# A change to a kernel

A Trainium2 kernel in raw Bass. Each change is traced through the code before it is run; then its result is given, and at the end why.

## The inputs

From the reference program:

~~~python
kernel_name = 'mk_conv_preact_d2_conv_nchw32_r4_d6d470'
~~~

The reference program's inputs, by name, type and shape:

~~~text
x: float32 [8, 32, 64, 64]
L0_conv_W_ih_f: float32 [64, 32]
L0_conv_W_hh_f: float32 [64, 16]
L0_conv_b_ih_f: float32 [64]
L0_conv_b_hh_f: float32 [64]
L0_conv_W_ih_b: float32 [64, 32]
L0_conv_W_hh_b: float32 [64, 16]
L0_conv_b_ih_b: float32 [64]
L0_conv_b_hh_b: float32 [64]
L0_conv_W_lin: float32 [32, 32]
L0_conv_b_lin: float32 [32]
L1_conv_conv_w: float32 [32, 32, 3, 3]
L1_conv_conv_b: float32 [32]
L1_conv_offx_dw_w: float32 [32, 1, 3, 3]
L1_conv_offx_dw_b: float32 [32]
L1_conv_offx_bn_g: float32 [32]
L1_conv_offx_bn_b: float32 [32]
L1_conv_offx_pw_w: float32 [9, 32, 1, 1]
L1_conv_offx_pw_b: float32 [9]
L1_conv_offy_dw_w: float32 [32, 1, 3, 3]
L1_conv_offy_dw_b: float32 [32]
L1_conv_offy_bn_g: float32 [32]
L1_conv_offy_bn_b: float32 [32]
L1_conv_offy_pw_w: float32 [9, 32, 1, 1]
L1_conv_offy_pw_b: float32 [9]
L1_conv_dscx_w: float32 [32, 32, 9]
L1_conv_dscy_w: float32 [32, 32, 9]
L1_conv_fus_w: float32 [32, 96, 1, 1]
L1_conv_fus_bn_g: float32 [32]
L1_conv_fus_bn_b: float32 [32]
~~~

## The kernel

This version passes the check below. Parts that the changes do not touch are left out, as marked.

~~~python
import concourse.bass as bass
from concourse import mybir
from contextlib import ExitStack
F32 = mybir.dt.float32
BF16 = mybir.dt.bfloat16
P = 128
Q = 4
C = 32
S = 64
PIX = S * S
L = 2 * PIX
HID = 16
K = 9
SEQ = 2 * S
ROWS = 8
CH = ROWS * S
NCH = L // CH
PAD = S + 2
PARTS = 3
# ... lines 20 to 34 stand in the diff
    ds = bass.ds
    ctx = ExitStack()
    with ctx:
        def sb(name, shape, dt=F32):
            return ctx.enter_context(nc.sbuf_tensor(name, shape, dt))
        def sem(name):
            return ctx.enter_context(nc.semaphore(name))
        xs = sb("xs", [P, L])
        img = sb("img", [P, 2 * PAD * PAD])
        seq = sb("seq", [P, (S + 1) * SEQ])
        wide = sb("wide", [P, 2 * L])
        offs = sb("offs", [P, 2 * L], BF16)
        wc = sb("wc", [P, 2, K * C])
        vecs = sb("vecs", [P, NVEC])
# ... lines 49 to 60 stand in the diff
        acc = seq[:, 0:L]
        accv = acc.rearrange("p (b h w) -> p b h w", b=2, h=S)
        o = 0
        def region(n):
            nonlocal o
            o += n
            return wide[:, o - n:o]
        wx_s = region(2 * 4 * P).rearrange("p (d g m) -> p d g m", d=2, g=4)
        whh_s = region(4 * P).rearrange("p (g m) -> p g m", g=4)
        wlin_s = region(2 * P).rearrange("p (d m) -> p d m", d=2)
        gb_f = region(2 * P)[0:12, :].rearrange("p (a m) -> p a m", a=2)
        gb_r = region(P)[0:12, :]
        gb_1 = region(P // 2)[0:12, :].bitcast(BF16)
        gb_2 = region(P // 2)[0:12, :].bitcast(BF16)
        gb_b = region(P // 2)[0:12, :].bitcast(BF16)
        gi_b = region(CH // 2)[0:12, :].bitcast(BF16)
        gc = region(2 * P)
        sif = region(2 * P)
        prod = region(2 * P)
        so = region(P)
        tc_ = region(P)
        dsc_s = region(2 * K * P)[0:C, :].rearrange("p (a k m) -> p a k m", a=2, k=K)
        f23_s = region(3 * C)[0:C, :].rearrange("p (a m) -> p a m", a=3)
        assert o <= 2 * L
        h_x = wide[:, 0:L]
        h_y = wide[:, L:2 * L]
        hxv = h_x.rearrange("p (b h w) -> p b h w", b=2, h=S)
# ... lines 88 to 98 stand in the diff
        of = offs[:, :].bitcast(F32)
# ... lines 100 to 108 stand in the diff
        xg_ready = sem("xg_ready"); gb_ready = sem("gb_ready")
        gif_ready = sem("gif_ready"); o_ready = sem("o_ready"); sif_ready = sem("sif_ready")
        prod_ready = sem("prod_ready"); c_ready = sem("c_ready"); tc_ready = sem("tc_ready")
        h_ready = sem("h_ready"); lin_ready = sem("lin_ready"); x1_ready = sem("x1_ready")
        fuse_mm = sem("fuse_mm"); zeroed = sem("zeroed"); fuse_ev = sem("fuse_ev"); pool_chain = sem("pool_chain")
# ... lines 114 to 136 stand in the diff
            for q in range(Q):
                for b in range(2):
                    sp.dma_start(xv[C * q:C * q + C, b], x[2 * q + b]).then_inc(x_in, 16)
# ... lines 140 to 148 stand in the diff
                for q in range(Q):
                    sp.dma_start(out[2 * q + b, :, h0:h0 + 16, :],
                                 fin.rearrange("p (b h w) -> p b h w", b=2, h=S)[C * q:C * q + C, b, h0:h0 + 16]
                                 ).then_inc(stored, 16)
            sp.wait_ge(stored, 16 * 8 * Q)
        @block.gpsimd
        def _(pool):
            chain = [0]
            def step(ins):
# ... lines 158 to 180 stand in the diff
                    s_ = slice(C * q, C * q + C)
                    w3 = wc[s_, a, :].rearrange("p (k o) -> p k o", k=K)
                    nc.gpsimd.tensor_copy(wm[s_, a, q, 0:P].rearrange("p (k o) -> p k o", k=4), w3[:, 0:8:2, :])
                    nc.gpsimd.tensor_copy(wm[s_, a, q, P:2 * P].rearrange("p (k o) -> p k o", k=4), w3[:, 1:8:2, :])
# ... lines 185 to 214 stand in the diff
            act.wait_ge(fuse_mm, 3)
# ... lines 216 to 222 stand in the diff
            norm_sqrt(GN1, 2)
            def gates(s, par, wait):
                act.wait_ge(gif_ready, wait)
                nc.scalar.activation(sif, ps[2 * par][:, P:3 * P], ACT.Sigmoid)
                nc.scalar.activation(gc[:, 0:P], ps[2 * par][:, 0:P], ACT.Tanh).then_inc(sif_ready, 1)
                act.wait_ge(o_ready, wait)
                nc.scalar.activation(so, ps[2 * par + 1][:, 0:P], ACT.Sigmoid)
                act.wait_ge(c_ready, wait)
                nc.scalar.activation(tc_, gc[:, P:2 * P], ACT.Tanh).then_inc(tc_ready, 1)
            with act.Fori(0, S // 2) as it:
                for par in range(2):
                    gates(None, par, it * 2 + (par + 1))
            norm_sqrt(GN2, 2)
            nc.scalar.nop().then_inc(conv_ev, 2)
            with act.Fori(0, NCH // 2) as it:
                for par in range(2):
# ... lines 239 to 244 stand in the diff
                for n in range(4):
# ... lines 246 to 268 stand in the diff
                v = ds(c * (L // 8), L // 8)
                nc.scalar.activation(fin[:, v], acc[:, v], ACT.Relu, bias=coef[:, BNF, 1, 0:1],
                                     scale=coef[:, BNF, 0, 0:1]).then_inc(fin_relu, 1)
        @block.vector
        def _(dve):
            chain = [0]
            def step(ins):
                chain[0] += 1
                ins.then_inc(link, 1)
                dve.wait_ge(link, chain[0])
            def norm(i, n, eps, gamma, beta):
                v = nc.vector
                m, var = mv[:, 0:n, 0], mv[:, 0:n, 1]
                t = [nt[:, j, 0:n] for j in range(8)]
                sc, sh = coef[:, i, 0, 0:n], coef[:, i, 1, 0:n]
                gm, gv = ps[NORM_BANK][:, 0:n], ps[NORM_BANK][:, 8:8 + n]
# ... lines 285 to 288 left out
                step(v.tensor_tensor(t[1], t[1], t[1], ALU.mult))
                v.tensor_tensor(t[1], t[1], var, ALU.add).then_inc(dev_in, 1)
                dve.wait_ge(var_out, i + 1)
                v.tensor_scalar(t[2], gv, float(eps), None, ALU.add).then_inc(sqrt_in, 1)
# ... lines 293 to 307 left out
            def stats_of(src, b):
                for r in range(NCH // 2):
                    n = b * (NCH // 2) + r
                    last = nc.vector.bn_stats(stats[:, n, :], src(b, r))
                return last
            def aggregate(n):
                for j in range(n):
                    k = NCH // n
                    last = nc.vector.bn_aggr(mv[:, j, :], stats[:, j * k:(j + 1) * k, :])
                step(last)
            flat = lambda t: (lambda b, r: t[:, b * PIX + r * CH:b * PIX + (r + 1) * CH])
            dve.wait_ge(x_in, 16 * 2 * Q)
# ... lines 320 to 324 left out
            for b in range(2):
                nc.vector.tensor_scalar(xg[:, b], xv[:, b], coef[:, GN1, 0, b:b + 1], coef[:, GN1, 1, b:b + 1],
                                        ALU.mult, ALU.add).then_inc(xg_ready, 1)
            dve.wait_ge(lstm_in, 16 * 5)
# ... lines 329 to 332 left out
            nc.vector.scalar_tensor_tensor(gb_b, gb_2, vecs[0:12, V_G2:V_G2 + 1], gb_r,
                                           ALU.mult, ALU.add).then_inc(gb_ready, 1)
            dve.wait_ge(zeroed, 1)
            nc.vector.nop().then_inc(h_ready, 1)
            with dve.Fori(0, S) as s_:
                dve.wait_ge(sif_ready, s_ + 1)
                nc.vector.tensor_tensor(prod, sif, gc, ALU.mult).then_inc(prod_ready, 1)
                dve.wait_ge(prod_ready, s_ + 1)
                nc.vector.tensor_tensor(gc[:, P:2 * P], prod[:, 0:P], prod[:, P:2 * P], ALU.add).then_inc(c_ready, 1)
                dve.wait_ge(tc_ready, s_ + 1)
                nc.vector.tensor_tensor(seq[:, ds((s_ + 1) * SEQ, SEQ)], so, tc_, ALU.mult).then_inc(h_ready, 1)
            nc.vector.nop().then_inc(x1_ready, 4)
            with dve.Fori(0, NCH // 2) as it:
                for par in range(2):
                    dve.wait_ge(lin_ready, it * 2 + (par + 1))
                    for b in range(2):
                        xr = xv[:, b, ds(it * 8 + 4 * par, 4), :]
                        nc.vector.scalar_tensor_tensor(
                            xr, ps[4 + par][:, :].rearrange("p (f b t) -> p b f t", f=4, b=2)[:, b],
                            vecs[:, V_BLIN:V_BLIN + 1], xr, ALU.add, ALU.add).then_inc(x1_ready, 1)
            dve.wait_ge(x1_ready, 4 + 2 * NCH)
# ... lines 354 to 358 left out
            for b in range(2):
                nc.vector.tensor_scalar(pad[:, b, 1:1 + S, 1:1 + S], xv[:, b], coef[:, GN2, 0, b:b + 1],
                                        coef[:, GN2, 1, b:b + 1], ALU.mult, ALU.add).then_inc(pad_ready, 1)
            dve.wait_ge(pad_ready, 2)
            for a in range(2):
                for t in range(9):
                    for b in range(2):
                        src = pad_rows(b, 0, t // 3, t % 3, S)
                        w = vecs[:, V_DW + 9 * a + t:V_DW + 9 * a + t + 1]
                        if t == 0:
                            ins = nc.vector.tensor_scalar(hv[a][:, b], src, w, vecs[:, V_DWB + a:V_DWB + a + 1],
                                                          ALU.mult, ALU.add)
                        else:
                            dve.wait_ge(dw_done, 18 * a + 2 * t + b - 1)
                            ins = nc.vector.scalar_tensor_tensor(hv[a][:, b], src, w, hv[a][:, b], ALU.mult, ALU.add)
                        ins.then_inc(dw_done, 1)
                dve.wait_ge(dw_done, 18 * (a + 1))
                h = (h_x, h_y)[a]
                stats_of(flat(h), 0)
# ... lines 378 to 430 stand in the diff
                    def chunk(r, rprev, ahead):
                        hats(r, g0, 0)
                        if ahead:
                            gather(a, b, rprev, 1, r * 2 + 2 * g0)
# ... lines 435 to 443 stand in the diff
            gather(1, 1, 7, 1, 2 * 2 * NCH)
            dve.wait_ge(out_read, 2 + 2 * 2 * NCH)
            stats_of(flat(acc), 0)
            step(stats_of(flat(acc), 1))
            aggregate(1)
            norm(BNF, 1, BN_EPS, vecs[:, V_FG:V_FG + 1], vecs[:, V_FB:V_FB + 1])
            for c in range(8):
                v = ds(c * (L // 8), L // 8)
                dve.wait_ge(fin_relu, c + 1)
                nc.vector.tensor_tensor(fin[:, v], fin[:, v], xs[:, v], ALU.add).then_inc(fin_ready, 1)
        @block.tensor
        def _(pe):
            mm = nc.tensor.matmul
            def norm_mm(i, n):
                m = avgs[:, 0 if i <= GN2 else 1, :]
                pe.wait_ge(mean_in, i + 1)
                mm(ps[NORM_BANK][:, 0:n], m, nt[:, 0, 0:n], start=True, stop=True).then_inc(mean_out, 1)
                pe.wait_ge(dev_in, i + 1)
                mm(ps[NORM_BANK][:, 8:8 + n], m, nt[:, 1, 0:n], start=True, stop=True).then_inc(var_out, 1)
            pe.wait_ge(conv_in, 16 * 6)
            for a in range(2):
                for k in range(K):
                    last = mm(ps[a][:, k * C:(k + 1) * C], dsc_s[:, a, k, :], f23_s[:, a, :], start=(k == 0), stop=(k == K - 1))
                last.then_inc(fuse_mm, 1)
            for t in range(9):
                last = mm(ps[2 + t // 4][:, (t % 4) * P:(t % 4 + 1) * P], cw_s[:, t, :], fus_s, start=(t % 4 == 0), stop=(t % 4 == 3 or t == 8))
            pe.wait_ge(misc_in, 32)
            mm(ps[5][:, 0:1], fus_s, vecs[:, V_CONVB:V_CONVB + 1], start=True, stop=True).then_inc(fuse_mm, 1)
# ... lines 472 to 479 left out
            def gates_h(col, par, count):
                pe.wait_ge(h_ready, count)
                for g in range(4):
                    last = mm(ps[2 * par + g // 3][:, (g % 3) * P:(g % 3 + 1) * P], whh_s[:, g, :], seq[:, col],
                              start=False, stop=(g >= 2))
                    if g == 2:
                        last.then_inc(gif_ready, 1)
                last.then_inc(o_ready, 1)
            pe.wait_ge(lstm_in, 16 * 5)
            pe.wait_ge(gb_ready, 1)
            pe.wait_ge(xg_ready, 2)
            pe.wait_ge(fuse_ev, 3)
            gates_x(0, S - 1, 0)
            with pe.Fori(0, S // 2 - 1) as it:
                for par in range(2):
                    gates_h(ds(it * (2 * SEQ) + par * SEQ, SEQ), par, it * 2 + (par + 1))
                    gates_x(ds(it * 2 + (par + 1), 1), ds(it * -2 + (S - 2 - par), 1), 1 - par)
            gates_h(ds((S - 2) * SEQ, SEQ), 0, S - 1)
            gates_x(S - 1, 0, 1)
            gates_h(ds((S - 1) * SEQ, SEQ), 1, S)
            pe.wait_ge(h_ready, S + 1)
            with pe.Fori(0, NCH // 2) as it:
                for par in range(2):
                    pe.wait_ge(x1_ready, it * 4 + (2 * par + 2))
                    mm(ps[4 + par][:, :], wlin_s[:, 0, :], seq[:, ds(it * (8 * SEQ) + (4 * par + 1) * SEQ, 4 * SEQ)],
                       start=True, stop=False)
                    for i in range(4):
                        last = mm(ps[4 + par][:, i * SEQ:(i + 1) * SEQ], wlin_s[:, 1, :],
                                  seq[:, ds(it * (-8 * SEQ) + (S - 4 * par - i) * SEQ, SEQ)], start=False, stop=(i == 3))
# ... lines 509 to 617 stand in the diff
    wx = np.zeros((P, 2, 4, P), f)
    whh = np.zeros((P, 4, P), f)
    wlin = np.zeros((P, 2, P), f)
    gb = np.zeros((12, 2, P), f)
    for q in range(Q):
        for d, n in enumerate("fb"):
            col = slice(q * 32 + d * HID, q * 32 + (d + 1) * HID)
            wih, wh = g[f"L0_conv_W_ih_{n}"], g[f"L0_conv_W_hh_{n}"]
            for j, t in enumerate(order):
                wx[q * 32:(q + 1) * 32, d, j, col] = wih[t * HID:(t + 1) * HID].T
                whh[col, j, col] = wh[t * HID:(t + 1) * HID].T
                for p in range(PARTS):
                    gb[4 * p + j, 0, col] = g[f"L0_conv_b_ih_{n}"][t * HID:(t + 1) * HID]
                    gb[4 * p + j, 1, col] = g[f"L0_conv_b_hh_{n}"][t * HID:(t + 1) * HID]
            wlin[col, d, q * 32:(q + 1) * 32] = g["L0_conv_W_lin"][:, d * HID:(d + 1) * HID].T
    gi = np.zeros((12, CH), f)
    for p in range(PARTS):
        for j in range(4):
            gi[4 * p + j, j * P:(j + 1) * P] = 1
    cw = np.zeros((P, K, P), f)
    fus = np.zeros((P, P), f)
    fw = g["L1_conv_fus_w"][:, :, 0, 0]
    for q in range(Q):
        s = slice(q * 32, (q + 1) * 32)
        for t in range(9):
            cw[s, t, s] = g["L1_conv_conv_w"][:, :, t // 3, t % 3]
        fus[s, s] = fw[:, 0:32].T
    f23 = np.zeros((C, 3, C), f)
    f23[:, 0] = fw[:, 32:64].T
    f23[:, 1] = fw[:, 64:96].T
    dsc = np.zeros((C, 2, K, P), f)
    pw = np.zeros((P, 2, NROW), f)
    vec = np.zeros((P, NVEC), f)
    for a, n in enumerate("xy"):
        w = g[f"L1_conv_dsc{n}_w"]
        pww, pwb = g[f"L1_conv_off{n}_pw_w"][:, :, 0, 0], g[f"L1_conv_off{n}_pw_b"]
        for q in range(Q):
            s = slice(q * 32, (q + 1) * 32)
            for k in range(K):
                dsc[:, a, k, s] = w[:, :, k]
            for p in range(PARTS):
                r = p * NOFF + q * K
                pw[s, a, r:r + K] = pww.T
                vec[r:r + K, V_PWB + a] = pwb
            vec[s, V_DWB + a] = g[f"L1_conv_off{n}_dw_b"]
            vec[s, V_BNG + a] = g[f"L1_conv_off{n}_bn_g"]
            vec[s, V_BNB + a] = g[f"L1_conv_off{n}_bn_b"]
            vec[s, V_DW + 9 * a:V_DW + 9 * a + 9] = g[f"L1_conv_off{n}_dw_w"].reshape(C, 9)
        vec[ONE_ROW, V_PWB + a] = 1
    for q in range(Q):
        s = slice(q * 32, (q + 1) * 32)
        vec[s, V_BLIN] = g["L0_conv_b_lin"]
# ... lines 670 to 677 stand in the diff
    avg = np.zeros((P, 2, P), f)
    avg[:, 0] = 0.5 * (ch[:, None] // 2 == ch[None] // 2)
    avg[:, 1] = 0.25 * (ch[:, None] % C == ch[None] % C)
    sel = np.zeros((NROW, NSEL, P), f)
    for n in range(NSEL):
        for e in range(2):
            q, k = (n // 4, 2 * (n % 4) + e) if n < 4 * Q else (2 * (n - 4 * Q) + e, 8)
            for p in range(PARTS):
# ... lines 686 to 695 stand in the diff
    from concourse import mybir as _mybir
    from concourse.bass_utils import run_bass_kernel_spmd as _run
    nc = _bacc.Bacc("TRN2", target_bir_lowering=False, num_devices=1)
    arrays, args = {}, {}
    for name, a in layout(inputs).items():
        a = _np.ascontiguousarray(a)
        arrays[f"in_{name}_dram"] = a
        args[name] = nc.dram_tensor(f"in_{name}_dram", a.shape, _mybir.dt.from_np(a.dtype), kind="ExternalInput").ap()
    args["fus"] = (args["fus"], args.pop("f23"))
    out = nc.dram_tensor("out_0_dram", (2 * Q, C, S, S), _mybir.dt.float32, kind="ExternalOutput").ap()
    build(nc, out=out, **args)
    r = _run(nc, [arrays], core_ids=[0])
    return r.results[0]["out_0_dram"]
~~~

## The check

Each version is built for the chip and then run in the instruction-level simulator with its race detector on. The run must end, and the outputs must be finite and agree with the reference within bounds. A version can fail by a data race, a semaphore race, a deadlock, NaN or inf, wrong values, a read of memory that it has not written, or a refusal by the build. The simulator fills memory that was never written with NaN and refuses most reads of bytes that still belong to an earlier tile.

## Change 1, to the kernel above

~~~diff
--- before.py
+++ after.py
@@ -20,15 +20,17 @@
 NOFF = Q * K
 ONE_ROW = PARTS * NOFF
 NROW = ONE_ROW + 2
+HROWS = ROWS // 2
+SL = HROWS * S
 NSEL = Q * 4 + 2
 GN_EPS = 1e-5
 BN_EPS = 1e-5
 GN1, GN2, BNX, BNY, BNF = range(5)
-(V_BLIN, V_CONVB, V_FG, V_FB, V_M1, V_M2, V_G1, V_G2) = range(8)
-V_DWB, V_BNG, V_BNB, V_PWB = 8, 10, 12, 14
-V_DW = 16
+(V_BLIN, V_CONVB, V_FG, V_FB, V_G1, V_G2) = range(6)
+V_DWB, V_BNG, V_BNB, V_PWB = 6, 8, 10, 12
+V_DW = 14
 NVEC = V_DW + 18
-def build(nc, x, wx, whh, wlin, gate_bias, gate_ind, cw, fus, dsc, pw, vec, avg, sel, pos, out):
+def build(nc, x, wx, whh, wlin, gate_bias, gate_ind, cw, fus, dsc, pw, dm, vec, avg, sel, pos, out):
     ACT = mybir.ActivationFunctionType
     ALU = mybir.AluOpType
     AX = mybir.AxisListType
@@ -49,12 +51,15 @@
         avgs = sb("avgs", [P, 2, P])
         sels = sb("sels", [NROW, NSEL, P], BF16)
         pws = sb("pws", [P, 2, NROW])
+        y8 = sb("y8", [P, 2, Q, HROWS, C])
         stats = sb("stats", [P, NCH, 6])
-        mv = sb("mv", [P, 2, 2])
-        nt = sb("nt", [P, 8, 2])
-        coef = sb("coef", [P, 5, 2, 2])
-        cbias = sb("cbias", [P, 1])
-        ps = [ctx.enter_context(nc.psum_tensor(f"ps{i}", [P, CH], F32)) for i in range(8)]
+        small = sb("small", [P, 41])
+        mv = small[:, 0:4].rearrange("p (n a) -> p n a", a=2)
+        nt = small[:, 4:20].rearrange("p (a n) -> p a n", n=2)
+        coef = small[:, 20:40].rearrange("p (i a n) -> p i a n", a=2, n=2)
+        cbias = small[:, 40:41]
+        psum = ctx.enter_context(nc.psum_tensor("psum", [P, 8 * CH], F32))
+        ps = [psum[:, i * CH:(i + 1) * CH] for i in range(8)]
         xv = xs[:, :].rearrange("p (b f t) -> p b f t", b=2, f=S)
         xg = img[:, 0:L].rearrange("p (b f t) -> p b f t", b=2, f=S)
         pad = img[:, :].rearrange("p (b h w) -> p b h w", b=2, h=PAD)
@@ -88,11 +93,10 @@
         hyv = h_y.rearrange("p (b h w) -> p b h w", b=2, h=S)
         hv = (hxv, hyv)
         o = 0
-        vt = region(2 * 4 * CH).rearrange("p (a k n) -> p a k n", a=2, k=4)
-        v8 = region(2 * CH).rearrange("p (a n) -> p a n", a=2)
-        yt = region(2 * ROWS * P).rearrange("p (a r m) -> p a r m", a=2, r=ROWS)
-        y8 = region(4 * ROWS * C).rearrange("p (a r m) -> p a r m", a=4, r=ROWS)
-        xc = region(2 * CH).rearrange("p (a n) -> p a n", a=2)
+        vt = region(2 * 4 * Q * SL).rearrange("p (a k q n) -> p a k q n", a=2, k=4, q=Q)
+        v8 = region(2 * 2 * SL).rearrange("p (a q n) -> p a q n", a=2, q=2)
+        yt = region(2 * Q * HROWS * P).rearrange("p (a q r m) -> p a q r m", a=2, q=Q, r=HROWS)
+        xc = region(2 * SL).rearrange("p (a n) -> p a n", a=2)
         wm = region(2 * Q * K * C).rearrange("p (a q n) -> p a q n", a=2, q=Q)
         assert o <= 2 * L
         fin = h_y
@@ -100,9 +104,10 @@
         cw_s = of[:, 0:K * P].rearrange("p (k m) -> p k m", k=K)
         cwf = of[:, K * P:2 * K * P].rearrange("p (k m) -> p k m", k=K)
         fus_s = of[:, 2 * K * P:2 * K * P + P]
+        dmask = seq[0:ONE_ROW + 1, L:L + NROW].bitcast(BF16).rearrange("p (a n) -> p a n", a=2)
         ob = [offs[:, a * L:(a + 1) * L] for a in range(2)]
         x_in = sem("x_in"); lstm_in = sem("lstm_in"); conv_in = sem("conv_in"); misc_in = sem("misc_in")
-        pos_in = sem("pos_in"); stored = sem("stored")
+        pos_in = sem("pos_in"); dmask_in = sem("dmask_in"); act_turn = sem("act_turn"); stored = sem("stored")
         mean_in = sem("mean_in"); mean_out = sem("mean_out"); dev_in = sem("dev_in")
         var_out = sem("var_out"); sqrt_in = sem("sqrt_in"); sqrt_out = sem("sqrt_out")
         norm_done = sem("norm_done"); link = sem("link")
@@ -114,23 +119,22 @@
         pad_zero = sem("pad_zero"); pad_ready = sem("pad_ready");
         conv_mm = sem("conv_mm"); conv_ev = sem("conv_ev")
         dw_done = sem("dw_done"); relu_done = sem("relu_done")
-        off_mm = sem("off_mm"); off_ev = sem("off_ev"); part1 = sem("part1"); rest1 = sem("rest1")
-        part2 = sem("part2"); part3 = sem("part3"); rows_set = sem("rows_set")
+        off_mm = sem("off_mm"); part1 = sem("part1"); rest1 = sem("rest1")
+        part2 = sem("part2"); rest2 = sem("rest2"); part3 = sem("part3"); rows_set = sem("rows_set")
         wm_zero = sem("wm_zero"); wm_ready = sem("wm_ready"); y8_zero = sem("y8_zero")
         xc_ready = sem("xc_ready"); d_ready = sem("d_ready"); d_read = sem("d_read"); v_ready = sem("v_ready")
         y_ready = sem("y_ready"); y_read = sem("y_read"); y8_ready = sem("y8_ready"); y8_read = sem("y8_read")
         out_ready = sem("out_ready"); out_read = sem("out_read"); fin_relu = sem("fin_relu"); fin_ready = sem("fin_ready")
         def pad_rows(b, row, dy, dx, n):
             return pad[:, b, ds(row + dy, n), dx:dx + S]
-        def slot_hats(q):
-            return 5 if q % 2 == 0 else 4
-        HATS = sum(slot_hats(q) for q in range(Q))
-        HATS_BEFORE = [0, 5, 9, 14]
-        def hat_tile(q, i):
-            return vt[:, q % 2, i, :] if i < 4 else v8[:, q // 2, :]
+        HATS = 9
+        def hat_tile(par, i):
+            return v8[:, par, :, :] if i == 8 else vt[:, par, i // 2, 2 * (i % 2):2 * (i % 2) + 2, :]
+        HAT_STEP = (0, 1, 3, 4, 6, 7, 9, 10, 12)
+        D_BANK, Y_BANK, Y8_BANK, O_BANK = (0, 1, 2), (3, 4), 5, (6, 7)
         ND = 3
-        D_BANK, Y_BANK, Y8_BANK, O_BANK = (0, 1, 2), (3, 4), 5, (6, 7)
         NORM_BANK = 7
+        CONV_SPLIT = 2
         block = ctx.enter_context(nc.Block())
         @block.sync
         def _(sp):
@@ -140,9 +144,11 @@
             sp.dma_start(wx_s, wx).then_inc(lstm_in, 16)
             sp.dma_start(whh_s, whh).then_inc(lstm_in, 16)
             sp.dma_start(wlin_s, wlin).then_inc(lstm_in, 16)
+            sp.wait_ge(lin_ready, NCH)
+            sp.dma_start(dmask, dm.bitcast(BF16)).then_inc(dmask_in, 16)
             sp.wait_ge(conv_ev, 2 + NCH)
             for a in range(2):
-                sp.dma_start(ob[a][ONE_ROW + 1:ONE_ROW + 2, :], pos).then_inc(pos_in, 16)
+                sp.dma_start(ob[a][ONE_ROW + 1:ONE_ROW + 2, :], pos.bitcast(BF16)).then_inc(pos_in, 16)
             for c in range(8):
                 sp.wait_ge(fin_ready, c + 1)
                 b, h0 = c // 4, 16 * (c % 4)
@@ -158,23 +164,13 @@
                 chain[0] += 1
                 ins.then_inc(pool_chain, 1)
                 pool.wait_ge(pool_chain, chain[0])
+            nc.gpsimd.memset(y8[:, :, :, :, :], 0.0).then_inc(y8_zero, 1)
             nc.gpsimd.memset(gc, 0.0)
             nc.gpsimd.memset(seq[:, 0:SEQ], 0.0).then_inc(zeroed, 1)
             pool.wait_ge(o_ready, S)
             nc.gpsimd.memset(pad[:, :, 0:PAD:PAD - 1, :], 0.0).then_inc(pad_zero, 1)
             nc.gpsimd.memset(pad[:, :, 1:1 + S, 0:PAD:PAD - 1], 0.0).then_inc(pad_zero, 1)
-            pool.wait_ge(conv_ev, 2 + NCH)
-            def part(a, c, ready, count, done):
-                pool.wait_ge(ready, count)
-                nc.gpsimd.tensor_copy(ob[a][0:ONE_ROW + 1, c], h_x[0:ONE_ROW + 1, c]).then_inc(done, 1)
-            for a in range(2):
-                part(a, ds(0, CH), off_ev, a * NCH + 3, part1)
-                with pool.Fori(1, NCH) as c:
-                    part(a, ds(c * CH, CH), off_ev, c + (a * NCH + 3), part1)
-                    part(a, ds((c - 1) * CH, CH), rest1, c + a * NCH, part2)
-                part(a, ds(L - CH, CH), rest1, (a + 1) * NCH, part2)
-            pool.wait_ge(part3, 2 * NCH)
-            nc.gpsimd.memset(y8, 0.0).then_inc(y8_zero, 1)
+            pool.wait_ge(part3, 2 + NCH)
             step(nc.gpsimd.memset(wm, 0.0))
             for a in range(2):
                 for q in range(Q):
@@ -185,30 +181,32 @@
                     last = nc.gpsimd.tensor_copy(wm[s_, a, q, 2 * P:2 * P + C], w3[:, 8, :])
             last.then_inc(wm_ready, 1)
             pool.wait_ge(wm_ready, 1)
-            def chunk_src(a, c):
-                b, r = c // 8, c % 8
-                if a == 0:
-                    return pad[:, b, 1 + ROWS * r:1 + ROWS * r + ROWS, 1:1 + S]
-                return pad[:, b, 1:1 + S, 1 + ROWS * r:1 + ROWS * r + ROWS].rearrange("p h w -> p w h")
-            for a in range(2):
-                for c in range(NCH):
-                    g = a * NCH + c
-                    if g >= 2:
-                        pool.wait_ge(y_ready, 2 * Q * (g - 1))
-                    nc.gpsimd.tensor_copy(xc[:, g % 2, :].rearrange("p (r n) -> p r n", r=ROWS),
-                                          chunk_src(a, c)).then_inc(xc_ready, 1)
+            def chunk(a, b, r, g, fresh):
+                for par in range(2):
+                    if not fresh:
+                        pool.wait_ge(y_ready, r * (2 * Q) + Q * (2 * g + par - 1))
+                    r4 = ds(r * ROWS + (1 + HROWS * par), HROWS)
+                    src = pad[:, b, r4, 1:1 + S] if a == 0 else pad[:, b, 1:1 + S, r4].rearrange("p h w -> p w h")
+                    nc.gpsimd.tensor_copy(xc[:, par, :].rearrange("p (r n) -> p r n", r=HROWS), src).then_inc(xc_ready, 1)
+            for a in range(2):
+                for b in range(2):
+                    g0 = a * NCH + b * 8
+                    if g0 == 0:
+                        chunk(a, b, 0, 0, True)
+                    with pool.Fori(1 if g0 == 0 else 0, 8) as r:
+                        chunk(a, b, r, g0, False)
         @block.scalar
         def _(act):
             act.dma_start(vecs[:, :], vec).then_inc(misc_in, 16)
             act.dma_start(avgs[:, :, :], avg).then_inc(misc_in, 16)
             act.dma_start(gb_f, gate_bias).then_inc(lstm_in, 16)
-            act.dma_start(gi_b, gate_ind).then_inc(lstm_in, 16)
+            act.dma_start(gi_b, gate_ind.bitcast(BF16)).then_inc(lstm_in, 16)
             act.dma_start(dsc_s, dsc).then_inc(conv_in, 16)
             act.dma_start(f23_s[:, 0:3, :], fus[1]).then_inc(conv_in, 16)
             act.dma_start(cw_s, cw).then_inc(conv_in, 16)
             act.dma_start(fus_s, fus[0]).then_inc(conv_in, 16)
             act.dma_start(pws[:, :, :], pw).then_inc(conv_in, 16)
-            act.dma_start(sels[:, :, :], sel).then_inc(conv_in, 16)
+            act.dma_start(sels[:, :, :], sel.bitcast(BF16)).then_inc(conv_in, 16)
             for a in range(2):
                 act.wait_ge(fuse_mm, a + 1)
                 nc.scalar.activation(wc[:, a, :], ps[a][:, 0:K * C], ACT.Copy, scale=-1.0).then_inc(fuse_ev, 1)
@@ -216,7 +214,7 @@
             for n in range(3):
                 m = min(4, K - 4 * n) * P
                 last = nc.scalar.activation(of[:, K * P + 4 * P * n:K * P + 4 * P * n + m], ps[2 + n][:, 0:m], ACT.Copy)
-            nc.scalar.activation(cbias[:, :], ps[5][:, 0:1], ACT.Copy).then_inc(fuse_ev, 1)
+            nc.scalar.activation(cbias, ps[5][:, 0:1], ACT.Copy).then_inc(fuse_ev, 1)
             def norm_sqrt(i, n):
                 act.wait_ge(sqrt_in, i + 1)
                 nc.scalar.activation(nt[:, 3, 0:n], nt[:, 2, 0:n], ACT.Sqrt).then_inc(sqrt_out, 1)
@@ -239,6 +237,7 @@
                     act.wait_ge(conv_mm, it * 2 + (par + 1))
                     nc.scalar.activation(acc[:, ds(it * (2 * CH) + par * CH, CH)], ps[par][:, :], ACT.Identity,
                                          bias=cbias[:, 0:1]).then_inc(conv_ev, 1)
+            nc.scalar.nop().then_inc(part3, 2)
             for a in range(2):
                 norm_sqrt(BNX + a, 1)
                 act.wait_ge(norm_done, BNX + a + 1)
@@ -246,23 +245,20 @@
                     v = wide[:, a * L + n * (L // 4):a * L + (n + 1) * (L // 4)]
                     nc.scalar.activation(v, v, ACT.Relu, bias=coef[:, BNX + a, 1, 0:1],
                                          scale=coef[:, BNX + a, 0, 0:1]).then_inc(relu_done, 1)
-            nc.scalar.nop().then_inc(off_ev, 2)
-            for a in range(2):
-                with act.Fori(0, NCH // 2) as it:
-                    for par in range(2):
-                        act.wait_ge(off_mm, it * 2 + (a * NCH + par + 1))
-                        if a == 1:
-                            act.wait_ge(part3, it * 2 + (par + 1))
-                        nc.scalar.activation(h_x[0:ONE_ROW + 1, ds(it * (2 * CH) + par * CH, CH)],
-                                             ps[par][0:ONE_ROW + 1, :], ACT.Identity,
-                                             bias=vecs[0:ONE_ROW + 1, V_PWB + a:V_PWB + a + 1]).then_inc(off_ev, 1)
-            act.wait_ge(part3, 2 * NCH)
+                with act.Fori(0, NCH // 4) as it:
+                    for ready, done in ((off_mm, part1), (rest1, part2), (rest2, part3)):
+                        for par in range(2):
+                            act.wait_ge(ready, it * 2 + (a * NCH // 2 + par + 1))
+                            act.sem_inc(act_turn, 1)
+                            nc.scalar.activation(ob[a][0:ONE_ROW + 1, ds(it * (4 * CH) + par * 2 * CH, 2 * CH)],
+                                                 psum[0:ONE_ROW + 1, par * 2 * CH:(par + 1) * 2 * CH], ACT.Identity,
+                                                 bias=vecs[0:ONE_ROW + 1, V_PWB + a:V_PWB + a + 1]).then_inc(done, 1)
             with act.Fori(0, 2 * NCH) as g:
-                for q in range(Q):
-                    for i in range(slot_hats(q)):
-                        n = HATS_BEFORE[q] + i
-                        act.wait_ge(d_ready, g * HATS + (n + 1))
-                        nc.scalar.activation(hat_tile(q, i), ps[D_BANK[n % ND]][:, :], ACT.Abs).then_inc(d_read, 1)
+                for par in range(2):
+                    for i in range(HATS):
+                        act.wait_ge(d_ready, g * (2 * HATS) + (par * HATS + i + 1))
+                        nc.scalar.activation(hat_tile(par, i), ps[D_BANK[i % ND]].rearrange("p (q n) -> p q n", q=2),
+                                             ACT.Abs).then_inc(d_read, 1)
             norm_sqrt(BNF, 1)
             act.wait_ge(norm_done, BNF + 1)
             for c in range(8):
@@ -378,53 +374,33 @@
                 step(stats_of(flat(h), 1))
                 aggregate(1)
                 norm(BNX + a, 1, BN_EPS, vecs[:, V_BNG + a:V_BNG + a + 1], vecs[:, V_BNB + a:V_BNB + a + 1])
-            def rest(a, c, count):
-                v = h_x[0:ONE_ROW + 1, c]
-                dve.wait_ge(part1, count)
-                nc.vector.scalar_tensor_tensor(v, ob[a][0:ONE_ROW + 1, c], vecs[0:ONE_ROW + 1, V_M1:V_M1 + 1], v,
-                                               ALU.mult, ALU.add).then_inc(rest1, 1)
-            def last_part(a, c, count):
-                dve.wait_ge(part2, count)
-                v = ob[a][0:ONE_ROW + 1, c]
-                nc.vector.scalar_tensor_tensor(v, v, vecs[0:ONE_ROW + 1, V_M2:V_M2 + 1], h_x[0:ONE_ROW + 1, c],
-                                               ALU.mult, ALU.add).then_inc(part3, 1)
-            for a in range(2):
-                rest(a, ds(0, CH), a * NCH + 1)
-                with dve.Fori(1, NCH) as c:
-                    rest(a, ds(c * CH, CH), c + (a * NCH + 1))
-                    last_part(a, ds((c - 1) * CH, CH), c + a * NCH)
-                last_part(a, ds(L - CH, CH), (a + 1) * NCH)
             nc.vector.nop().then_inc(out_read, 2)
-            dve.wait_ge(part3, 2 * NCH)
             dve.wait_ge(y8_zero, 1)
-            def hats(g, gn, q):
-                for i in range(slot_hats(q)):
-                    v = hat_tile(q, i)
-                    dve.wait_ge(d_read, g * HATS + (gn * HATS + HATS_BEFORE[q] + i + 1))
+            def hats(r, g, par):
+                for i in range(HATS):
+                    v = hat_tile(par, i)
+                    dve.wait_ge(d_read, r * (2 * HATS) + (g * 2 * HATS + par * HATS + i + 1))
                     nc.vector.tensor_scalar(v, v, 1.0, 1.0, ALU.min, ALU.subtract).then_inc(v_ready, 1)
-                    if i == 3:
-                        evac_y(g, gn, q, 0)
-                evac_y(g, gn, q, 1)
-                if q % 2 == 0:
-                    dve.wait_ge(y8_ready, g * 2 + (2 * gn + q // 2 + 1))
-                    for e in range(2):
-                        last = nc.vector.tensor_copy(
-                            y8[S * e:S * e + S, q + e, :, :],
-                            ps[Y8_BANK][S * e:S * e + S, 0:ROWS * C].rearrange("p (r m) -> p r m", r=ROWS))
-                    last.then_inc(y8_read, 1)
-            def evac_y(g, gn, q, half):
-                dve.wait_ge(y_ready, g * (2 * Q) + (gn * 2 * Q + 2 * q + half + 1))
-                nc.vector.tensor_copy(yt[:, q % 2, 4 * half:4 * half + 4, :],
-                                      ps[Y_BANK[half]][:, :].rearrange("p (r m) -> p r m", r=4)).then_inc(y_read, 1)
-            def gather(a, b, r, half, count):
-                s_ = slice(2 * C * half, 2 * C * half + 2 * C)
-                if a == 0:
-                    v = accv[s_, b, ds(ROWS * r, ROWS), :]
-                else:
-                    v = accv[s_, b, :, ds(ROWS * r, ROWS)].rearrange("p h w -> p w h")
+                    if i % 2 == 1 and i > 1:
+                        evac_y(r, g, par, i // 2 - 1)
+                evac_y(r, g, par, 3)
+                dve.wait_ge(y8_ready, r * 2 + (2 * g + par + 1))
+                for e in range(2):
+                    last = nc.vector.tensor_copy(
+                        y8[S * e:S * e + S, par, e:Q:2, :, :],
+                        ps[Y8_BANK][S * e:S * e + S, 0:2 * HROWS * C].rearrange("p (q r m) -> p q r m", q=2, r=HROWS))
+                last.then_inc(y8_read, 1)
+            def evac_y(r, g, par, q):
+                dve.wait_ge(y_ready, r * (2 * Q) + (g * 2 * Q + par * Q + q + 1))
+                nc.vector.tensor_copy(yt[:, par, q, :, :], ps[Y_BANK[q % 2]].rearrange("p (r m) -> p r m", r=HROWS)
+                                      ).then_inc(y_read, 1)
+            def gather(a, b, r, par, count):
+                r4 = ds(r * ROWS + HROWS * par, HROWS)
+                v = accv[:, b, r4, :] if a == 0 else accv[:, b, :, r4].rearrange("p h w -> p w h")
                 dve.wait_ge(out_ready, count)
-                nc.vector.tensor_tensor(v, ps[O_BANK[half]][s_, :].rearrange("p (r n) -> p r n", r=ROWS), v,
+                nc.vector.tensor_tensor(v, ps[O_BANK[par]][:, 0:SL].rearrange("p (r n) -> p r n", r=HROWS), v,
                                         ALU.add).then_inc(out_read, 1)
+            dve.wait_ge(part3, 2 + NCH)
             for a in range(2):
                 for b in range(2):
                     g0 = a * NCH + b * 8
@@ -435,9 +411,7 @@
                         elif g0:
                             gather((g0 // 8 - 1) // 2, (g0 // 8 - 1) % 2, 7, 1, 2 * g0)
                         hats(r, g0, 1)
-                        hats(r, g0, 2)
                         gather(a, b, r, 0, r * 2 + (2 * g0 + 1))
-                        hats(r, g0, 3)
                     chunk(0, None, False)
                     with dve.Fori(1, 8) as r:
                         chunk(r, r - 1, True)
@@ -509,109 +483,109 @@
                     last.then_inc(lin_ready, 1)
             norm_mm(GN2, 2)
             pe.wait_ge(pad_ready, 2)
-            for b in range(2):
-                with pe.Fori(0, 4) as it:
+            def conv(b, lo, hi):
+                with pe.Fori(lo, hi) as it:
                     for par in range(2):
                         pe.wait_ge(conv_ev, it * 2 + (8 * b + par + 1))
                         for t in range(9):
-                            last = mm(ps[par][:, :], cwf[:, t, :], pad_rows(b, it * (2 * ROWS) + ROWS * par, t // 3, t % 3, ROWS),
+                            last = mm(ps[par], cwf[:, t, :], pad_rows(b, it * (2 * ROWS) + ROWS * par, t // 3, t % 3, ROWS),
                                       start=(t == 0), stop=(t == 8))
                         last.then_inc(conv_mm, 1)
+            conv(0, 0, 4)
+            conv(1, 0, CONV_SPLIT)
             norm_mm(BNX, 1)
-            norm_mm(BNY, 1)
+            conv(1, CONV_SPLIT, 4)
             pe.wait_ge(conv_ev, 2 + NCH)
-            for a in range(2):
+            pe.wait_ge(dmask_in, 16)
+            for a in range(2):
+                if a == 1:
+                    norm_mm(BNY, 1)
                 pe.wait_ge(relu_done, 4 * (a + 1))
                 for b in range(2):
-                    with pe.Fori(0, 4) as it:
-                        for par in range(2):
-                            pe.wait_ge(off_ev, it * 2 + (a * NCH + 8 * b + par + 1))
-                            r0 = ds(it * (2 * ROWS) + ROWS * par, ROWS)
+                    with pe.Fori(0, 2) as it:
+                        for n in range(4):
+                            if n % 2 == 0:
+                                pe.wait_ge(part3, it * 2 + (a * NCH // 2 + 4 * b + n // 2 + 1))
+                            r0 = ds(it * (4 * ROWS) + ROWS * n, ROWS)
                             rhs = hv[a][:, b, r0, :] if a == 0 else hv[a][:, b, :, r0].rearrange("p h w -> p w h")
-                            mm(ps[par][0:NROW, :], pws[:, a, :], rhs, start=True, stop=True).then_inc(off_mm, 1)
-            def dist(a, c_off, q, i, wait):
-                n = HATS_BEFORE[q] + i
-                k = 4 * q + i if i < 4 else 4 * Q + q // 2
-                if wait is not None:
-                    pe.wait_ge(d_read, wait)
-                mm(ps[D_BANK[n % ND]][:, :], sels[:, k, :], offs[0:NROW, c_off], start=True, stop=True
-                   ).then_inc(d_ready, 1)
-            def project(a, par, q, r):
+                            last = mm(ps[n][0:NROW, :], pws[:, a, :], rhs, start=True, stop=True)
+                            if n % 2 == 1:
+                                last.then_inc(off_mm, 1)
+                        for m, (ready, done) in enumerate(((part1, rest1), (part2, rest2))):
+                            for n in range(4):
+                                if n % 2 == 0:
+                                    pe.wait_ge(ready, it * 2 + (a * NCH // 2 + 4 * b + n // 2 + 1))
+                                last = mm(ps[n][0:NROW, :], dmask[:, m, :],
+                                          ob[a][0:ONE_ROW + 1, ds(it * (4 * CH) + (8 * b + n) * CH, CH)],
+                                          start=False, stop=True, skip_group_check=True)
+                                if n % 2 == 1:
+                                    last.then_inc(done, 1)
+            def dist(s, slots, par, off, i):
+                if not (isinstance(s, int) and (s + slots) * HATS + i < ND):
+                    pe.wait_ge(d_read, s * HATS + (slots * HATS + i - ND + 1))
+                for e in range(2):
+                    k = 4 * Q + e if i == 8 else 4 * (2 * (i % 2) + e) + i // 2
+                    last = mm(ps[D_BANK[i % ND]][:, e * SL:(e + 1) * SL], sels[:, k, :], offs[0:NROW, off],
+                              start=(e == 0), stop=(e == 1))
+                last.then_inc(d_ready, 1)
+            def project(a, s, slots, par, q, r):
                 x_r = xc[:, par, r * S:(r + 1) * S]
-                bank, rr = ps[Y_BANK[r // 4]], r % 4
+                if r == 0 and not (isinstance(s, int) and (s + slots) * Q + q < 2):
+                    pe.wait_ge(y_read, s * Q + (slots * Q + q - 1))
                 for e in range(2):
-                    last = mm(bank[S * e:S * e + S, rr * P:(rr + 1) * P], x_r, wm[:, a, q, e * P:(e + 1) * P],
-                              start=(rr == 0), stop=(rr == 3))
-                if rr == 3:
+                    last = mm(ps[Y_BANK[q % 2]][S * e:S * e + S, r * P:(r + 1) * P], x_r, wm[:, a, q, e * P:(e + 1) * P],
+                              start=(r == 0), stop=(r == HROWS - 1))
+                if r == HROWS - 1:
                     last.then_inc(y_ready, 1)
-                if q % 2 == 0:
-                    for e in range(2):
-                        last = mm(ps[Y8_BANK][S * e:S * e + S, r * C:(r + 1) * C], x_r, wm[:, a, q + e, 2 * P:2 * P + C],
-                                  start=(r == 0), stop=(r == ROWS - 1))
-                    if r == ROWS - 1:
-                        last.then_inc(y8_ready, 1)
-            def prepare_begin(q, g, gn):
-                if q == 0:
-                    pe.wait_ge(xc_ready, g + (gn + 1))
-            def slot(a, par, q, cur, nxt):
-                for r in range(ROWS):
-                    if nxt is not None:
-                        na, npar, nq, ng, ngn, off = nxt
-                        if r == 0:
-                            prepare_begin(nq, ng, ngn)
-                        if r < slot_hats(nq):
-                            n = HATS_BEFORE[nq] + r + HATS * ngn
-                            w = None if (isinstance(ng, int) and ng * HATS + n < ND) else ng * HATS + (n - ND + 1)
-                            dist(na, off, nq, r, w)
-                        if r % 4 == 0:
-                            u = 2 * (Q * ngn + nq) + r // 4
-                            if not (isinstance(ng, int) and ng * 2 * Q + u < 2):
-                                pe.wait_ge(y_read, ng * (2 * Q) + (u - 1))
-                        if r == 0 and nq % 2 == 0:
-                            m = 2 * ngn + nq // 2
-                            if not (isinstance(ng, int) and ng * 2 + m < 1):
-                                pe.wait_ge(y8_read, ng * 2 + m)
-                        project(na, npar, nq, r)
-                    if cur is not None:
-                        q, g, gn = cur
-                        if r == 0:
-                            pe.wait_ge(v_ready, g * HATS + (HATS * gn + HATS_BEFORE[q] + slot_hats(q)))
-                            pe.wait_ge(y_read, g * (2 * Q) + (2 * (Q * gn + q) + 2))
-                            pe.wait_ge(y8_read, g * 2 + (2 * gn + q // 2 + 1))
-                            if q % 2 == 0:
-                                pe.wait_ge(out_read, g * 2 + (2 * gn + q // 2 + 1))
-                        o_ap = ps[O_BANK[q // 2]][C * q:C * q + C, r * S:(r + 1) * S]
-                        for k in range(4):
-                            mm(o_ap, yt[:, q % 2, r, k * C:(k + 1) * C], vt[:, q % 2, k, r * S:(r + 1) * S],
-                               start=(r == 0 and k == 0), stop=False)
-                        last = mm(o_ap, y8[:, q, r, :], v8[:, q // 2, r * S:(r + 1) * S], start=False, stop=(r == ROWS - 1))
-                        if r == ROWS - 1 and q % 2 == 1:
-                            last.then_inc(out_ready, 1)
+                if q == 0 and r == 0 and not (isinstance(s, int) and s + slots < 1):
+                    pe.wait_ge(y8_read, s + slots)
+                e, n = q % 2, (q // 2) * HROWS + r
+                last = mm(ps[Y8_BANK][S * e:S * e + S, n * C:(n + 1) * C], x_r, wm[:, a, q, 2 * P:2 * P + C],
+                          start=(n == 0), stop=(n == 2 * HROWS - 1))
+                if q == Q - 1 and r == HROWS - 1:
+                    last.then_inc(y8_ready, 1)
+            GROUPS = HROWS * 5
+            STEPS = Q * HROWS
+            def product(par, group):
+                r, k = group // 5, group % 5
+                cols = slice(r * S, (r + 1) * S)
+                for q in range(Q):
+                    w, v = ((y8[:, par, q, r, :], v8[:, par, q // 2, cols]) if k == 4 else
+                            (yt[:, par, q, r, k * C:(k + 1) * C], vt[:, par, k, q, cols]))
+                    last = mm(ps[O_BANK[par]][C * q:C * q + C, cols], w, v, start=(group == 0), stop=(group == GROUPS - 1))
+                if group == GROUPS - 1:
+                    last.then_inc(out_ready, 1)
+            def slot(a, s, slots, par, off):
+                if slots is not None:
+                    pe.wait_ge(v_ready, s * HATS + (slots + 1) * HATS)
+                    pe.wait_ge(y_read, s * Q + (slots + 1) * Q)
+                    pe.wait_ge(y8_read, s + (slots + 1))
+                    pe.wait_ge(out_read, s + (slots + 1))
+                for i in range(STEPS):
+                    if off is not None:
+                        nslots = 0 if slots is None else slots + 1
+                        if i == 0:
+                            pe.wait_ge(xc_ready, s + (nslots + 1))
+                        if i in HAT_STEP:
+                            dist(s, nslots, 1 - par, off, HAT_STEP.index(i))
+                        project(a, s, nslots, 1 - par, i // HROWS, i % HROWS)
+                    if slots is not None:
+                        for group in range(i * GROUPS // STEPS, (i + 1) * GROUPS // STEPS):
+                            product(par, group)
             pe.wait_ge(pos_in, 32)
-            pe.wait_ge(part3, 2 * NCH)
+            pe.wait_ge(part3, 2 + NCH)
             pe.wait_ge(wm_ready, 1)
             for a in range(2):
-                base = a * NCH
-                off0 = a * L
-                slot(a, 0, 0, None, (a, 0, 0, 0, base, ds(off0, CH)))
-                def pair(g, c_of, last_pair):
+                s0 = 2 * a * NCH
+                slot(a, s0, None, 1, ds(a * L, SL))
+                with pe.Fori(0, NCH - 1) as g:
                     for par in range(2):
-                        gn = base + par
-                        for q in range(Q):
-                            if q < Q - 1:
-                                nxt = (a, par, q + 1, g, gn, c_of(par))
-                            elif last_pair and par == 1:
-                                nxt = None
-                            else:
-                                nxt = (a, 1 - par, 0, g, gn + 1, c_of(par + 1))
-                            slot(a, par, q, (q, g, gn), nxt)
-                with pe.Fori(0, NCH // 2 - 1) as it:
-                    pair(it * 2, lambda k: ds(it * (2 * CH) + (off0 + k * CH), CH), False)
-                pair(NCH - 2, lambda k: ds(off0 + (NCH - 2 + k) * CH, CH), True)
+                        slot(a, g * 2, s0 + par, par, ds(g * CH + (a * L + (par + 1) * SL), SL))
+                slot(a, 2 * NCH - 2, s0, 0, ds(a * L + L - SL, SL))
+                slot(a, 2 * NCH - 2, s0 + 1, 1, None)
             norm_mm(BNF, 1)
 def layout(inputs):
     import numpy as np
-    import ml_dtypes
     f = np.float32
     g = {k: np.asarray(v) for k, v in inputs.items()}
     order = (2, 0, 1, 3)
@@ -670,8 +644,6 @@
         vec[s, V_CONVB] = g["L1_conv_conv_b"]
         vec[s, V_FG] = g["L1_conv_fus_bn_g"]
         vec[s, V_FB] = g["L1_conv_fus_bn_b"]
-    vec[NOFF:ONE_ROW, V_M1] = -1
-    vec[2 * NOFF:ONE_ROW, V_M2] = -1
     vec[4:12, V_G1] = -1
     vec[8:12, V_G2] = -1
     ch = np.arange(P)
@@ -686,10 +658,14 @@
                 sel[p * NOFF + q * K + k, n, e * S:(e + 1) * S] = 1
             sel[ONE_ROW, n, e * S:(e + 1) * S] = -np.arange(S)
             sel[ONE_ROW + 1, n, e * S:(e + 1) * S] = 1
+    dm = np.zeros((ONE_ROW + 1, 2, NROW), f)
+    for m in range(2):
+        rows = np.arange((m + 1) * NOFF, ONE_ROW)
+        dm[rows, m, rows] = -1
     pos = np.tile(np.arange(S), L // S)[None].astype(f)
-    bf = ml_dtypes.bfloat16
-    return dict(x=g["x"], wx=wx, whh=whh, wlin=wlin, gate_bias=gb, gate_ind=gi.astype(bf), cw=cw, fus=fus, f23=f23,
-                dsc=dsc, pw=pw, vec=vec, avg=avg, sel=sel.astype(bf), pos=pos.astype(bf))
+    bits = lambda a: (a.view(np.uint32) >> 16).astype(np.uint16)
+    return dict(x=g["x"], wx=wx, whh=whh, wlin=wlin, gate_bias=gb, gate_ind=bits(gi), cw=cw, fus=fus, f23=f23,
+                dsc=dsc, pw=pw, dm=bits(dm), vec=vec, avg=avg, sel=bits(sel), pos=bits(pos))
 def kernel(**inputs):
     import numpy as _np
     import concourse.bacc as _bacc
~~~

### Trace

1. The diff, hunk by hunk.
- Constants: HROWS=4, SL=256; V_M1/V_M2 go, vec has 32 columns; `dm` is a new input.
- Buffers: `y8` leaves `wide` for its own tensor; mv, nt, coef, cbias move into `small`; PSUM becomes one tensor, ps[i] being slices.
- Regions vt, v8, yt, xc are reshaped; `dmask` lies in seq columns L to L+110.
- Semaphores: dmask_in, act_turn, rest2 are new; off_ev goes.
- SP: dmask DMA after lin_ready; bitcasts.
- Pool: early y8 memset; the part copies go; xc comes in half chunks.
- ACT: evacuates banks 0-1 and 2-3 three times into ob; Abs over 9 hats per slot.
- DVE: rest/last_part go; hats, evac_y, gather are per half chunk.
- PE: conv is split round norm_mm(BNX); dmask matmuls; new slot pipeline.
- layout: dm, uint16 bits.

2. Space, in bytes per partition: xs 32768, img 34848, seq 33280, wide 65536, offs 32768, wc 2304, vecs 128, avgs 1024, sels 4608, pws 880, y8 4096, stats 384, small 164. The sum is 212788. The Trainium skill's SBUF page gives about 208 KiB, 212992. Rounding each tensor to 32 bytes adds 44, giving 212832, which fits. In `wide`: 8192+1024+4096+512+2304=16128, at most 16384. `small` splits as 4+16+20+1=41, with matching rearranges.

3. Does dmask hit live data? It uses seq columns 8192 to 8301 of 8320, the last LSTM row. SP waits `lin_ready` at 16, which PE raises after the last linear matmul reading that row, and PE had waited h_ready at S+1. acc is seq[:, 0:L], so conv evacuation stays clear. PE waits `dmask_in` at 16.

4. Conv split. `conv(1, 0, 2)`, the norm, `conv(1, 2, 4)` keep the same counts, 8b+2it+par+1. Could it block? DVE's BNX norm needs the two norm matmuls, then ACT's Sqrt; ACT gets there after PE finishes conv, which waits only on conv_ev. It proceeds.

5. Offset splitting. Trip 0: part3 holds 2 from the nop, and PE waits 1 and 2. Trip k waits 2k+1, reached by ACT's third par-0 evacuation of trip k-1. The last trip, k=7, waits 15 and 16; the total is 2+16=18, as Pool, DVE and PE expect. ACT waits off_mm 2it+8a+par+1 against two increments per PE trip. rest1 is raised after both matmuls of a bank pair have read ob, so the second ob write is ordered.
The start=False matmuls add, since the first matmul set those bits. Values: X+b, then X-hi+b on rows 36 up, then a further subtraction on rows 72 up. Row 108 gives 1 each time, so the scheme is right. The ACT read spans two banks, which the Trainium skill's advanced page permits. `act_turn` is incremented and waited on nowhere printed, so it orders nothing and clashes with no wait.

6. cwf lies in offs: can ob[0] overwrite it early? The first ob write follows off_mm, raised behind all conv matmuls in PE order; pos waits for conv_ev at 18. Closed. The new uses of wide start after part3 reaches 18, behind all reads of h_x and h_y; vt's first write follows d_ready, which PE raises after that wait.

7. Distances. Slot s, hat i uses bank i%3 and waits d_read 9s+i-2, so hat i-3 has been read. e=0 starts the bank; e=1 finds its columns' bits clear and overwrites. The index 4*(2*(i%2)+e)+i//2 agrees with hat_tile's q=2*(i%2)+e. v8's q//2 agrees with y8's e:Q:2 copy.

8. Pipeline, trip by trip. The slot(a,0,None,1) call prepares slot 0. Step 8 (q=2) waits for y_read of q=0, which DVE performs after hat 3, distributed at step 4. Step 12 needs the q=1 evacuation after hat 5, distributed at step 7. DVE reaches hats(s) before gather(s-1), so PE can finish slot s-1. The loop covers slots 0 to 29, then 30 and 31; off ends at L-SL. out_read starts at 2 and slot s waits s+1, meaning gather s-2. The last gather expects out_ready 64. No cycle appears.
yt and y8 at one parity are rewritten after gather s-2, whose out_ready follows the product reads. vt is rewritten after d_ready, which is behind those products in PE order.

9. Does Pool rewrite xc only after all its readers? Pool waits `y_ready, r * (2 * Q) + Q * (2 * g + par - 1)`. For slot 2 (r=1, par=0, g=0) that is 8-4=4: the four y_ready increments of slot 0. In `project` with q=3, r=3, `last.then_inc(y_ready, 1)` sits on the e=1 matmul into the Y bank. Below it comes another reader of the same `x_r`: `last = mm(ps[Y8_BANK]..., x_r, wm[:, a, q, 2 * P:2 * P + C], ...)`, and only after it `last.then_inc(y8_ready, 1)`.
So the fourth y_ready can be seen while the Y8 matmul that follows still has to read xc[:, 0, 192:256]. Pool then writes all of xc[:, 0, :]. Does another wait cover it? Pool's chunk waits on nothing but y_ready; y8_ready is awaited only by DVE. The in-order completion stated in the Trainium skill's TensorE page covers matmuls before the increment, not the one after.

10. Was this covered in the old order? There Y8 projections ran only for even q, so the q=3 increments came behind all of them. Now q=3 has its own Y8 matmul after the increment. Slot 3 waits 8 and meets the same gap with slot 1; a middle case, slot 20, waits 76 while slot 18's last Y8 read is outside it; slot 63 waits 248 likewise.

11. Remaining places. The Y8 bank is 256 columns, its start at n==0 falling in separate quadrants for e=0 and 1; y8_read guards reuse. O banks start at group 0 in each quadrant, and later rows overwrite clear bits. The y8 memset precedes DVE's wait on y8_zero.

12. Weighing. Counts, banks, space and values close. What stays open is the write-after-read on xc between Pool's tensor_copy and PE's final Y8 projection of the slot two earlier. It is unordered on every trip, though the time gap favours the reader, so values would likely be right. A detector that follows ordering should report it; one that saw only overlap might not. The forecast is a data race.

Verdict before the run: it fails with a data race (chance of passing: 24 in 100).

### Result

The version failed with a data race.

~~~text
RaceCondition: Single-core race (core 0)
WRITE(wide) without proper synchronization with prior op READ(wide) which is PE instruction #1318, but this WRITE is only synchronized with PE instructions through #1317.
Prior Instruction I-2989 :  PE Matmult out=[dt.float32@psum_set+264928:[[4096, 64], [1, 32]]] in=[dt.float32@wide_set+14944:[[16384, 128], [1, 32]], dt.float32@wide_set+13504:[[16384, 128], [1, 64]]] start_tensor_calc=False stop_tensor_calc=True tile_size=(128, 64) tile_position=(0, 64)  update:S[y8_ready]++1
Current Instruction I-157 :  PL TensorCopy out=[dt.float32@wide_set+13312:[[16384, 128], [1, 256]]] in=[dt.float32@img_set:R[Pool_tmp_166][[8712, 128], [66, 4], [1, 64]]]  update:S[xc_ready]++1
~~~

## Trying a fix

Step 9 found this. PE #1318 reads wide+13504, which is xc[:, 0, 192:256], with wm at 14944 (a=0, q=3) and raises y8_ready; Pool's TensorCopy writes 256 columns from 13312. Its y_ready wait reaches only #1317. Pool must wait for the last reader's own increment, one per slot.

~~~diff
--- before.py
+++ after.py
@@ -185,5 +185,5 @@
                 for par in range(2):
                     if not fresh:
-                        pool.wait_ge(y_ready, r * (2 * Q) + Q * (2 * g + par - 1))
+                        pool.wait_ge(y8_ready, r * 2 + (2 * g + par - 1))
                     r4 = ds(r * ROWS + (1 + HROWS * par), HROWS)
                     src = pad[:, b, r4, 1:1 + S] if a == 0 else pad[:, b, 1:1 + S, r4].rearrange("p h w -> p w h")
~~~

The slot being filled is 2(g+r)+par, so the new count is exactly the y8_ready total after the slot two earlier. That increment follows every Y and Y8 read of the half in PE order. Slot 2 waits 1, slot 63 waits 62. PE raises these counts before it needs the new half, so no cycle appears, and later increments share PE's order. A further race in the tail, hidden by this stop, is the remaining risk. Chance of passing: 86 in 100.

The patched version passed the check.

The run confirms that this one wait closes the reported race and that no second fault fails the check; it was not run on a chip. The patch cures the fault: `y8_ready` rises on the slot's last reader of `xc`. It gives up only the chance for Pool to start its refill before that final Y8 matmul. The rest of the change stays.

## Why change 1 failed

A refill by another engine must wait for an increment that is on, or behind, the last read of the buffer. The Trainium skill's TensorE page states that matmuls complete in program order, so such an increment covers the Y reads too.

In the passing kernel before the change, Y8 projections ran only for even q, so the last `y_ready` increment, at q=3, was on the last reader.

On a chip nothing printed orders the pair either, and the overview page calls unsynced access a real hazard. Whether the write overtakes this short read is not run.

The trace in hindsight. The forecast was right. Steps 9 and 10 decided it, and they hold; slots 3, 20 and 63 do give 8, 76 and 248.

Step 12's "values would likely be right" is a guess; the message reports no values. The left-out lines carried no weight in the finding. The pass of the patched version settles that the doubts closed elsewhere (space, counts, pipeline waits, dmask) do not fail this check. Step 12's doubt about an overlap-only detector is settled: the message reports missing synchronization. No second fault showed.

To carry over. When a change adds or moves a matmul that reads a buffer, check that the count the buffer's refiller waits for is reached only by an increment on the last reader in issue order, or on something ordered behind it. In-order matmul completion vouches for earlier matmuls, not for the one issued after the increment.
